# A change to a kernel

A Trainium2 kernel in raw Bass. Each change is traced through the code before it is run; then its result is given, and at the end why.

## The inputs

From the reference program:

~~~python
kernel_name = 'mk_flamingo_gated_d4_seqx_r8_870fe3'
~~~

The reference program's inputs, by name, type and shape:

~~~text
x: float32 [64, 128, 128]
ctx_1024: float32 [64, 120, 128]
mask_1x1xSxS2_ik1: int32 [1, 1, 128, 120]
g_xattn: float32 [4]
g_ffn: float32 [4]
L0_xattn_Wq: float32 [8, 8]
L0_xattn_Wk: float32 [8, 8]
L0_xattn_Wv: float32 [8, 8]
L0_xattn_Wo: float32 [128, 128]
L0_xattn_bo: float32 [128]
L0_ffn_rW1: float32 [64, 128]
L0_ffn_rb1: float32 [64]
L0_ffn_ln_g: float32 [64]
L0_ffn_ln_b: float32 [64]
L0_ffn_rW2: float32 [8, 64]
L0_ffn_rb2: float32 [8]
L0_ffn_qW: float32 [8, 128, 128]
L0_ffn_qb: float32 [8, 128]
L0_ffn_kW: float32 [8, 128, 128]
L0_ffn_kb: float32 [8, 128]
L0_ffn_vW: float32 [8, 128, 128]
L0_ffn_vb: float32 [8, 128]
L0_ffn_oW: float32 [8, 128, 128]
L0_ffn_ob: float32 [8, 128]
L1_xattn_W_out: float32 [128, 128]
L1_ffn_gate_w: float32 [128, 32]
L1_ffn_gate_b: float32 [32]
L1_ffn_w1: float32 [32, 128, 512]
L1_ffn_b1: float32 [32, 512]
L1_ffn_w2: float32 [32, 512, 128]
L1_ffn_b2: float32 [32, 128]
L2_xattn_Wq: float32 [128, 128]
L2_xattn_Wk: float32 [128, 128]
L2_xattn_Wv: float32 [128, 128]
L2_xattn_Wo: float32 [128, 128]
L2_ffn_gate_w: float32 [128, 8]
L2_ffn_w1: float32 [8, 128, 512]
L2_ffn_w2: float32 [8, 512, 128]
L3_xattn_w_sim: float32 [384]
L3_xattn_b_sim: float32 [1]
L3_xattn_W_qv: float32 [512, 128]
L3_xattn_b_qv: float32 [128]
L3_ffn_Win: float32 [128, 64]
L3_ffn_bin_: float32 [64]
L3_ffn_W1: float32 [64, 16]
L3_ffn_b1: float32 [64, 16]
L3_ffn_W2: float32 [64, 16]
L3_ffn_b2: float32 [64]
L3_ffn_Wout: float32 [64, 128]
L3_ffn_bout: float32 [128]
~~~

## The kernel

This version passes the check below. Parts that the changes do not touch are left out, as marked.

~~~python
from contextlib import ExitStack
import concourse.bass as bass
from concourse import mybir
F32 = mybir.dt.float32
F16 = mybir.dt.float16
BF16 = mybir.dt.bfloat16
U32 = mybir.dt.uint32
ALU = mybir.AluOpType
ACT = mybir.ActivationFunctionType
AX = mybir.AxisListType
P = 128
B = 64
S = 128
D = 128
NC = 120
T = B * S
HEADS = 16
HD = D // HEADS
# ... lines 19 to 25 left out
SETS = 4
TERMS = 3
TILE = 64
KROWS = TERMS * 2 * HD
MAXROW = KROWS
def strided(ap, offset, dims):
    return bass.AP(tensor=ap.tensor, offset=offset, ap=dims)
# ... lines 33 to 36 left out
        sb = self.sb
# ... lines 38 to 49 left out
    def sb(self, name, shape, dt=F32, ctx=None):
        return (ctx or self.ctx).enter_context(self.nc.sbuf_tensor(self.unique(name), shape, dt))
# ... lines 52 to 56 left out
    def sem(self, name, ctx):
        s = ctx.enter_context(self.nc.semaphore(name))
        self.numbers.add(s.num)
        return s
# ... lines 61 to 71 left out
        s_x, s_g, s_zero, s_ident = (core.sem(n, ctx) for n in ("li_x", "li_g", "li_zero", "li_ident"))
        s_ctx = [core.sem(f"li_ctx{i}", ctx) for i in range(2)]
        s_tr, s_out = (core.sem(n, ctx) for n in ("li_tr", "li_out"))
# ... lines 75 to 122 left out
def layernorm_transpose(nc, core, name):
# ... lines 124 to 127 left out
    N, PER = B // PARTS, steps // PARTS
    with ExitStack() as ctx:
# ... lines 130 to 135 left out
        s_st, s_ar, s_std, s_rstd, s_xn_dve, s_xn_act, s_tr, s_out = (
            core.sem(f"{name}_{n}", ctx) for n in ("st", "ar", "std", "rstd", "xn_dve", "xn_act", "tr", "out"))
        with nc.Block() as block:
            @block.vector
            def _(dve):
                def moments(part):
                    cols = bass.ds(part * N, N)
# ... lines 143 to 156 left out
                def invert(part):
                    cols = bass.ds(part * N, N)
                    dve.wait_ge(s_std, part + 1)
                    dve.reciprocal(core.rstd[:, cols], std[:, cols]).then_inc(s_rstd, 1)
                    dve.wait_ge(s_rstd, part * 5 + 1)
                    r, t = core.rstd[:, cols], tmp[1][:, cols]
                    dve.scalar_tensor_tensor(t, r, -0.5, r, ALU.mult, ALU.mult).then_inc(s_rstd, 1)
                    dve.wait_ge(s_rstd, part * 5 + 2)
                    dve.tensor_tensor(t, t, tmp[0][:, cols], ALU.mult).then_inc(s_rstd, 1)
                    dve.wait_ge(s_rstd, part * 5 + 3)
                    dve.scalar_tensor_tensor(r, t, 1.5, r, ALU.add, ALU.mult).then_inc(s_rstd, 1)
                    dve.wait_ge(s_rstd, part * 5 + 4)
                    dve.scalar_tensor_tensor(shift[:, cols], core.mean[:, cols], -1.0, r, ALU.mult,
                                             ALU.mult).then_inc(s_rstd, 1)
                    dve.wait_ge(s_rstd, part * 5 + 5)
# ... lines 172 to 201 left out
            def _(act):
                def root(part):
                    act.wait_ge(s_ar, part * 7 + 7)
                    cols = bass.ds(part * N, N)
# ... lines 206 to 210 left out
                def apply(part):
                    act.wait_ge(s_rstd, part * 5 + 5)
                    for k in range(PER):
                        g = part * PER + k
                        act.wait_ge(s_tr, g + 1)
                        for j in range(2, GB):
                            b = g * GB + j
                            ins = act.activation(xn[k % 2][:, j, :], x[:, b, :], ACT.Identity,
                                                 bias=shift[:, bass.ds(b, 1)], scale=core.rstd[:, bass.ds(b, 1)])
# ... lines 220 to 231 left out
def store_output(nc, core, out):
    with ExitStack() as ctx:
        s_st = core.sem("so_store", ctx)
# ... lines 235 to 241 left out
def head_attention(nc, core, name, wq, wk, wv, wo, scale, bias=None, mask=None, ctx_keys=True, experts=1,
                   gate=None, coef=None, sigmoid=False):
    NK = NC if ctx_keys else S
    PAIRS = B // 2
    U = B
    BUFS = 4
    LEAD = BUFS - 1
    UNROLL = 2 * BUFS
    DMAS = 2 + 4
    softmax = not sigmoid
    staged = experts > 1
    krows = KROWS + 1 if softmax and mask is None else KROWS
    x, ident = core.x, core.ident
    with ExitStack() as ctx:
        def sb(n, shape, dt=F32):
            return core.sb(f"{name}_{n}", shape, dt, ctx)
        def sem(n):
            return core.sem(f"{name}_{n}", ctx)
        w_q, w_k, w_v = sb("w_q", [D, D]), sb("w_k", [D, D]), sb("w_v", [D, D])
        w_o = sb("w_o", [P, 2, D])
        if staged:
            next_q, next_k, next_v = sb("next_q", [D, D]), sb("next_k", [D, D]), sb("next_v", [D, D])
            next_o = sb("next_o", [P, 2, D])
        else:
            next_q, next_k, next_v, next_o = w_q, w_k, w_v, w_o
        xs = [sb(f"xs{i}", [D, 2 * S]) for i in range(BUFS)]
        kvs = [sb(f"kvs{i}", [D, 2 * NC]) for i in range(BUFS)] if ctx_keys else xs
        q_half = sb("q_half", [P, 2, 2 * S], F16)
        k_half = sb("k_half", [P, 2, 2 * NK], F16)
# ... lines 271 to 289 stand in the diff
            ones_row = sb("ones_row", [1, NC], BF16)
            maxrow = [sb(f"maxrow{i}", [1, HEADS, S], BF16) for i in range(2)]
        if bias is not None:
            b_q, b_k, b_v = sb("b_q", [P, 1]), sb("b_k", [P, 1]), sb("b_v", [P, 2])
            next_bq, next_bk = (sb("next_bq", [P, 1]), sb("next_bk", [P, 1])) if staged else (b_q, b_k)
        k_dram = nc.dram_tensor(f"{name}_k_dram", (BUFS, TERMS, P, 2 * NK), F16, kind="Internal").ap()
        q_dram = nc.dram_tensor(f"{name}_q_dram", (BUFS, TERMS, P, 2 * S), F16, kind="Internal").ap()
        ps_misc = core.ps(f"{name}_ps_misc", [P, 512], ctx)
        ps_proj = core.ps(f"{name}_ps_proj", [P, 512], ctx)
# ... lines 299 to 328 stand in the diff
                self.u = e * U + k
                self.odd = j % 2
# ... lines 331 to 337 stand in the diff
            def body(e, head, last):
                def at(k, kp, j):
                    s = Slot(e, k, j, head, last)
                    s.pr, s.kp = e * PAIRS + kp, kp
                    slot(s)
# ... lines 343 to 347 left out
                for j in range(UNROLL):
                    at(U - UNROLL + j, PAIRS - BUFS + j // 2, j)
            body(0, True, experts == 1)
            if experts > 2:
                with eng.Fori(1, experts - 1) as e:
# ... lines 353 to 359 stand in the diff
        def pair_index(s):
            return s.kp + LEAD - PAIRS if isinstance(s.kp, int) and s.kp + LEAD >= PAIRS else s.kp + LEAD
        with nc.Block() as block:
            @block.sync
            def _(sp):
                for s in FREE:
                    sp.sem_inc(s, AHEAD[id(s)])
                def load_next(e):
                    sp.dma_start(next_q[:, :], wq[bass.ds(e, 1), :, :].rearrange("a i o -> (a i) o")).then_inc(s_next, 16)
                    sp.dma_start(next_k[:, :], wk[bass.ds(e, 1), :, :].rearrange("a i o -> (a i) o")).then_inc(s_next, 16)
# ... lines 370 to 393 stand in the diff
                        src = k_dram[par].rearrange("a (r h t) n -> h (a r) (t n)", h=2, t=SETS)[h]
                        sp.dma_start(kst[par][TILE * h:TILE * h + KROWS, :, :, :].rearrange("p t i k -> p (t i k)"),
# ... lines 396 to 422 stand in the diff
                    pool.wait_ge(s_pv, cnt(s_pv, pr - LEAD))
                    todo = [(xs, core.xnT, 2 * S)] + ([(kvs, core.ctxT, 2 * NC)] if ctx_keys else [])
                    for dst, src, n in todo:
                        if isinstance(kp, int):
                            plain_copy(dst[par][:, :], src[:, kp * n:(kp + 1) * n]).then_inc(s_xs, 1)
                        else:
                            pool.tensor_copy(dst[par][:, :], src[:, bass.ds(kp * n, n)]).then_inc(s_xs, 1)
                def make_half(pr, src, half, made, low):
                    pool.tensor_tensor(half[:, 0, :], src[:, :], zeros[:, 0:src.shape[1]], ALU.add).then_inc(made, 1)
# ... lines 432 to 438 left out
                def switch_qk(e):
                    pool.wait_ge(s_next, (e + 1) * NEXT)
                    plain_copy(w_q[:, :], next_q[:, :]).then_inc(s_wqk, 1)
                    plain_copy(w_k[:, :], next_k[:, :]).then_inc(s_wqk, 1)
                    plain_copy(b_q[:, :], next_bq[:, :]).then_inc(s_wqk, 1)
                    plain_copy(b_k[:, :], next_bk[:, :]).then_inc(s_wqk, 1)
                for n in range(LEAD):
                    copy_pair(n, n, n)
                if staged:
                    switch_qk(0)
# ... lines 449 to 455 stand in the diff
                        plain_copy(w_o[:, :, :].rearrange("p h d -> p (h d)"),
                                   next_o[:, :, :].rearrange("p h d -> p (h d)")).then_inc(s_wo, 1)
                    if s.scores and s.more and not s.odd:
                        copy_pair(s.pr + LEAD, pair_index(s), (s.j // 2 + LEAD) % BUFS)
                    if staged and s.at(QK_AT) and not s.last:
                        pool.wait_ge(s_qk, (s.e + 1) * PAIRS)
                        pool.wait_ge(s_qke, cnt(s_qke, (s.e + 1) * (2 * PAIRS)))
# ... lines 463 to 470 left out
            def _(pe):
# ... lines 472 to 478 left out
                def project_v(pr, par, projected):
                    pe.wait_ge(s_qke, cnt(s_qke, projected * 2))
                    for i in range(2):
                        mm = pe.matmul(ps_proj[0:NK, i * D:(i + 1) * D], kvs[par][:, i * NK:(i + 1) * NK], w_v[:, :],
                                       start=True, stop=True)
# ... lines 484 to 490 stand in the diff
                    if mask is not None:
                        for h in range(2):
                            pe.matmul(ps_s[:, 512 * h:512 * h + 4 * NK], core.ident_bf[:, :],
                                      strided(maskneg[:, :], 0, [[NC, P], [0, 4], [1, NC]]), start=True, stop=False,
# ... lines 495 to 504 stand in the diff
                                    mm.then_inc(s_score, 1)
                def score_t(u, p, par, i):
                    banks = [ps_st[(2 * p + h) % 3][0:NK, :] for h in range(2)]
                    if p == 0 and softmax:
                        pe.wait_ge(s_negd, cnt(s_negd, (u + 1) * 16))
                    pe.wait_ge(s_prob, cnt(s_prob, u * 4 + p))
                    if mask is not None:
                        for h in range(2):
                            pe.matmul(banks[h], maskneg[:, :],
                                      strided(core.ident_bf[:, :], 0, [[P, P], [0, 4], [1, P]]),
                                      start=True, stop=False, skip_group_check=True)
                    for c in range(2 * p, 2 * p + 2):
# ... lines 517 to 560 stand in the diff
                        mm = pe.matmul(ps_out, src[:, half * S:(half + 1) * S], w_o[:, half, :], start=half == 0,
# ... lines 562 to 580 stand in the diff
                for n in range(LEAD):
                    project_qk(n, n)
                def slot(s):
                    u, i, live = s.u, s.odd, s.live
                    if s.scores and not s.odd:
# ... lines 586 to 611 stand in the diff
                        project_v(s.pr, s.j // 2, s.pr + LEAD if s.more or s.kp + LEAD == PAIRS else experts * PAIRS)
                    if s.scores and s.odd and s.more:
                        if staged and s.at(QK_AT + 2):
                            pe.wait_ge(s_wqk, 4 * (s.e + 2))
                        project_qk(s.pr + LEAD, (s.j // 2 + LEAD) % BUFS)
                    if live[2]:
                        score_t(u - 2, 1, s.buf(2), i)
# ... lines 619 to 626 stand in the diff
                    act.wait_ge(s_qlo, cnt(s_qlo, pr))
                    act.wait_ge(s_klo, cnt(s_klo, pr))
                    for dst, src, b in ((q_full, ps_proj[:, 0:2 * S], 0), (k_full, ps_proj[:, 256:256 + 2 * NK], 1)):
                        if bias is not None:
                            ins = act.activation(dst[:, :], src, ACT.Identity, bias=(b_q, b_k)[b][:, 0:1])
                        else:
                            ins = act.activation(dst[:, :], src, ACT.Copy)
                        ins.then_inc(s_qke, 1)
                def take_v(pr, par):
                    act.wait_ge(s_pv, cnt(s_pv, pr + 1))
# ... lines 637 to 643 stand in the diff
                    if n == 0:
# ... lines 645 to 659 stand in the diff
                        dst = qbd[par][MAXROW:TILE + MAXROW + 1:TILE, :, :, i, :].rearrange("p t s q -> p (t s) q")
                    else:
                        dst = maxrow[i][:, :, :]
                    act.dma_start(dst, negmax[:, :]).then_inc(s_negd, 16)
                for n in range(LEAD):
                    take_qk(n)
                def slot(s):
# ... lines 667 to 684 stand in the diff
                for i in range(BUFS):
                    dve.memset(qbd[i][:, :, :, :, :], 0.0).then_inc(s_clear, 1)
                    if softmax and mask is None:
# ... lines 688 to 704 stand in the diff
                def maxima(u, p, i):
# ... lines 706 to 727 stand in the diff
                    by = gate[:, bass.ds(k * experts + e, 1)] if gate is not None else coef
                    dve.scalar_tensor_tensor(xb, ps_out, by, xb, ALU.mult, ALU.add).then_inc(s_upd, 1)
                def add_folded(e):
                    dve.wait_ge(s_fold, e + 1)
                    dve.tensor_tensor(next_o[0:1, 1, :], next_o[0:1, 1, :], ps_fold, ALU.add).then_inc(s_folded, 1)
                if staged:
# ... lines 734 to 756 stand in the diff
    lead = -(-depth // unroll) * unroll
    for i in range(lead):
        slot(i, i % unroll, lambda d, i=i: 0 <= i - d < n)
    with eng.Fori(lead // unroll, n // unroll) as it:
# ... lines 761 to 765 left out
    def __init__(self, core, name, ctx, ahead=0):
        self.sem, self.ahead = core.sem(name, ctx), ahead
# ... lines 768 to 773 left out
def project_tokens(nc, core, name, srcT, w, M, dst, bias=None):
    GB = 4
    steps = B // GB
    with ExitStack() as ctx:
        w_sb = core.sb("w_sb", [P, P], ctx=ctx)
        b_sb = core.sb("b_sb", [P, 1], ctx=ctx)
        rows = [core.sb(f"rows{i}", [P, GB * S], ctx=ctx) for i in range(2)]
# ... lines 781 to 783 left out
        s_mm, s_rows, s_tr, s_out = (Signal(core, f"{name}_{n}", ctx, a) for n, a in
                                     (("mm", 0), ("rows", 2), ("tr", 2), ("out", 2)))
# ... lines 786 to 835 left out
        s_in, s_tr, s_out = (Signal(core, f"{name}_{n}", ctx, a) for n, a in (("in", 0), ("tr", 2), ("out", 2)))
# ... lines 837 to 862 left out
def top_two(nc, core, name, logits, E, oh, w, rank=None):
    with ExitStack() as ctx:
        desc_i = core.sb("desc_i", [P, E], mybir.dt.int32, ctx)
        desc = core.sb("desc", [P, E], ctx=ctx)
        top = [core.sb(f"top{i}", [P, B], ctx=ctx) for i in range(2)]
# ... lines 868 to 873 left out
        with nc.Block() as block:
# ... lines 875 to 881 left out
            def _(dve):
                done = [0]
# ... lines 884 to 989 left out
def context_attention(nc, core, name, w_out, scale, coef, mix=None):
# ... lines 991 to 995 left out
        probs = [core.sb(f"{name}_probs{i}", [P, GB, P], ctx=ctx) for i in range(2)]
# ... lines 997 to 999 left out
        sums = [core.sb(f"{name}_sums{i}", [P, GB], ctx=ctx) for i in range(2)]
        recip = [core.sb(f"{name}_recip{i}", [P, GB], ctx=ctx) for i in range(2)]
# ... lines 1002 to 1011 left out
        ps_s, ps_t, ps_a, ps_o = ([core.ps(f"{name}_{n}{i}", [P, 512], ctx) for i in range(2)]
                                  for n in ("ps_s", "ps_t", "ps_a", "ps_o"))
        s_w, s_small, s_zero = (core.sem(f"{name}_{n}", ctx) for n in ("w", "small", "zero"))
        s_val = [core.sem(f"{name}_val{i}", ctx) for i in range(4)]
        s_query, s_score, s_max, s_exp, s_rec, s_pn, s_tr, s_pt, s_av, s_at, s_out, s_upd = (
            Signal(core, f"{name}_{n}", ctx, 4) for n in
            ("query", "score", "max", "exp", "rec", "pn", "tr", "pt", "av", "at", "out", "upd"))
# ... lines 1019 to 1190 left out
def best_token_context(nc, core, name, w_sim, w1, b_sim, hc):
    GB = 4
    steps = B // GB
    with ExitStack() as ctx:
        own = core.sb("own", [P, B, 1], ctx=ctx)
        best = core.sb("best", [P, P], ctx=ctx)
        wide = nc.dram_tensor(f"{name}_wide", (B, S), F32, kind="Internal").ap()
# ... lines 1198 to 1203 left out
            top, total, weight = (core.sb(n, [P, 1], ctx=ictx) for n in ("top", "total", "weight"))
# ... lines 1205 to 1302 left out
def dense_experts(nc, core, name, w1_dram, w2_dram, gate):
    GB, CH = 4, F2 // P
# ... lines 1305 to 1312 left out
        s_h, s_rel, s_y, s_upd = (Signal(core, f"{name}_{n}", ctx, a) for n, a in
                                  (("h", 0), ("rel", 4), ("y", 2), ("upd", 3)))
# ... lines 1315 to 1380 left out
    with nc.allow_non_contiguous_dma(reason="a few thousand words of weights, once"):
# ... lines 1382 to 1394 left out
def feature_mlps(nc, core, name, inp, coef, out):
    CHUNK, HALF = 1024, 64
    N = B * S // 2 // CHUNK
# ... lines 1398 to 1409 left out
        ps_s = [core.ps(f"ps_s{i}", [P, CHUNK], ctx) for i in range(2)]
        ps_g = core.ps("ps_g", [P, CHUNK], ctx)
        ps_o = [core.ps(f"ps_o{i}", [P, 4 * D], ctx) for i in range(2)]
        s_diag, s_prep, s_bias, s_s, s_hid, s_byd, s_byp, s_gsb, s_out, s_upd, s_st = (
            core.sem(f"{name}_{n}", ctx) for n in
            ("diag", "prep", "bias", "s", "hid", "byd", "byp", "gsb", "out", "upd", "st"))
# ... lines 1416 to 1464 left out
                def project_out(i, q):
                    pe.wait_ge(s_gsb, i + 1)
                    pe.wait_ge(s_upd, 2 * (i * (PER // 4) + q))
                    for b in range(4):
                        cols = slice((4 * q + b) * S, (4 * q + b + 1) * S)
                        for half in range(2):
                            rows = slice(HALF * half, HALF * half + HALF)
                            mm = pe.matmul(ps_o[half][:, b * D:(b + 1) * D], g[i % 2][rows, cols], w_out[rows, :],
                                           start=True, stop=True)
                    mm.then_inc(s_out, 1)
# ... lines 1475 to 1517 left out
                def update(i, q):
                    k = i * (PER // 4) + q
                    dve.wait_ge(s_out, k + 1)
                    for half in range(2):
                        dve.wait_ge(s_bias, 2 * k + half + 1)
                        for b in range(4):
                            xb = core.x[:, batches(i, q)[half] + b, :]
                            ins = dve.scalar_tensor_tensor(xb, ps_o[half][:, b * D:(b + 1) * D], coef, xb, ALU.mult,
                                                           ALU.add)
                        ins.then_inc(s_upd, 1)
# ... lines 1528 to 1538 left out
def dispatch_tables(nc, core, inp, place, fetch, weight):
    with ExitStack() as ctx:
# ... lines 1541 to 1550 left out
        before = core.sb("before", [P, P], ctx=ctx)
        ones = core.sb("ones", [P, P], ctx=ctx)
        pos, full, row, base = (core.sb(n, [P, B], ctx=ctx) for n in ("pos", "full", "row", "base"))
        N, BANKS = B * E1, B * E1 // 512
# ... lines 1555 to 1611 left out
FILL = 8
# ... lines 1613 to 1665 left out
def expert_mlps(nc, core, name, inp, xe, ye):
    CH, FC, HALF = ROWS1 // P, F1 // P, ROWS1 // 2
    with ExitStack() as ctx:
        rows = [core.sb(f"rows{i}", [P, CH, D], ctx=ctx) for i in range(2)]
# ... lines 1670 to 1681 left out
        s_st = [core.sem(f"{name}_st{i}", ctx) for i in range(2)]
        s_tr, s_xT, s_h, s_gelu, s_y, s_out = (Signal(core, f"{name}_{n}", ctx, a) for n, a in (
            ("tr", 2), ("xT", 2), ("h", 8), ("gelu", 8), ("y", 4), ("out", 3)))
# ... lines 1685 to 1788 left out
        s_upd = Signal(core, "ga_upd", ctx, 3)
# ... lines 1790 to 1830 left out
def routed_experts(nc, core, inp):
    xe = nc.dram_tensor("f1_xe", (E1 * ROWS1, D), F32, kind="Internal").ap()
# ... lines 1833 to 1847 left out
        core = Core(nc, ctx)
        core.inp = inp
# ... lines 1850 to 1899 left out
def output_rows(np, wo, bo=None):
# ... lines 1901 to 2003 left out
~~~

## The check

Each version is built for the chip and then run in the instruction-level simulator with its race detector on. The run must end, and the outputs must be finite and agree with the reference within bounds. A version can fail by a data race, a semaphore race, a deadlock, NaN or inf, wrong values, a read of memory that it has not written, or a refusal by the build. The simulator fills memory that was never written with NaN and refuses most reads of bytes that still belong to an earlier tile. The race detector takes semaphore waits and drains, with what follows from them, as order. Queue order serves between TensorE's matmuls and transposes, except in the row-tile case below; on another engine it does not order a compute instruction's write after an earlier compute instruction's read, whatever the distance. It also counts as data races, when nothing orders them, two engines on one PSUM bank and 32-partition quadrant, reads included; two matmuls from different row tiles of one tiling mode into one bank and quadrant; and two Pool instructions in which different Q7 cores both read or both write the same 16 partitions, the cores being counted from each operand's start partition. A wait on an engine's compute instruction covers its earlier compute instructions. Most reads of SBUF or PSUM bytes last written under another tensor's name are refused, padding included.

## Change 1, to the kernel above

~~~diff
--- before.py
+++ after.py
@@ -271,19 +271,17 @@
         zeros = sb("zeros", [P, 2 * S])
         q_full, k_full = sb("q_full", [P, 2 * S]), sb("k_full", [P, 2 * NK])
         kst = [sb(f"kst{i}", [P, SETS, 2, NK], F16) for i in range(BUFS)]
-        qbd = [sb(f"qbd{i}", [P, SETS, 2, 2, S], F16) for i in range(BUFS)]
+        qbd = [sb(f"qbd{i}", [P, 2, SETS, 2, S], F16) for i in range(BUFS)]
         vpad = [[sb(f"vpad{i}{j}", [P, SETS, 4, 32]) for j in range(2)] for i in range(BUFS)]
         probs = [sb(f"probs{i}", [P, SETS, 4 * S]) for i in range(2)]
-        o_sb = [sb(f"o_sb{i}", [P, 2 * S]) for i in range(2)]
+        o_sb = [sb(f"o_sb{i}", [P, 2 * S]) for i in range(4)]
         if softmax:
             rowmax = [sb(f"rowmax{i}", [P, HEADS]) for i in range(2)]
             negmax = sb("negmax", [HEADS, S], BF16 if mask is not None else F16)
-            sums = sb("sums", [P, S])
-            recip = sb("recip", [P, S])
-            is_sum = sb("is_sum", [P, 2])
-            sum_last = sb("sum_last", [P, 32])
-            o_norm = sb("o_norm", [P, 2 * S])
-            spread = sb("spread", [P, 2, P])
+            sums = [sb(f"sums{i}", [P, S]) for i in range(2)]
+            recip = [sb(f"recip{i}", [P, S]) for i in range(2)]
+            o_norm = [sb(f"o_norm{i}", [P, 2 * S]) for i in range(2)]
+            unit_row = sb("unit_row", [1, S])
         if mask is not None:
             maskraw = sb("maskraw", [P, NC], mybir.dt.int32)
             maskneg = sb("maskneg", [P, NC], BF16)
@@ -299,30 +297,35 @@
         ps_po = core.ps(f"{name}_ps_o", [P, 512], ctx)
         ps_s = core.ps(f"{name}_ps_s", [P, 1024], ctx)
         ps_st = [core.ps(f"{name}_ps_st{i}", [P, 512], ctx) for i in range(3)]
-        ps_fold, ps_mt, ps_out = ps_misc[0:1, 0:D], ps_misc[0:HEADS, 256:384], ps_misc[:, 384:512]
-        ps_o, ps_sum = ps_po[:, 0:2 * S], ps_po[:, 2 * S:4 * S]
+        ps_fold, ps_out = ps_misc[0:1, 0:D], ps_misc[:, 384:512]
+        ps_o, ps_mt = ps_po[:, 0:2 * S], ps_po[0:HEADS, 2 * S:3 * S]
         s_const, s_zero, s_clear, s_ones, s_mask = (sem(n) for n in ("const", "zero", "clear", "ones", "mask"))
-        s_next, s_wqk, s_wv, s_wo, s_fold, s_folded = (sem(n) for n in ("next", "wqk", "wv", "wo", "fold", "folded"))
+        s_next, s_next_o, s_wqk, s_wv, s_wo, s_fold, s_folded = (
+            sem(n) for n in ("next", "next_o", "wqk", "wv", "wo", "fold", "folded"))
         s_xs, s_qk, s_qke, s_qhi, s_khi, s_qlo, s_klo, s_bounce = (
             sem(n) for n in ("xs", "qk", "qke", "qhi", "khi", "qlo", "klo", "bounce"))
         s_stack = [sem(f"stack{i}") for i in range(BUFS)]
         s_pv, s_v, s_score, s_max, s_mt, s_neg, s_negd, s_st, s_prob = (
             sem(n) for n in ("pv", "v", "score", "max", "mt", "neg", "negd", "st", "prob"))
-        s_av, s_sumc, s_o, s_rec, s_sum, s_norm, s_out, s_upd = (
-            sem(n) for n in ("av", "sumc", "o", "rec", "sum", "norm", "out", "upd"))
+        s_av, s_o, s_rec, s_mul, s_norm, s_out, s_upd = (sem(n) for n in ("av", "o", "rec", "mul", "norm", "out", "upd"))
+        s_sums = [sem(f"sums{i}") for i in range(2)]
+        s_turn = sem("turn")
         AHEAD = {id(s_qke): 2, id(s_qlo): 1, id(s_klo): 1, id(s_bounce): 1, id(s_pv): 4, id(s_v): 6, id(s_max): 2,
-                 id(s_mt): 2, id(s_neg): 1, id(s_negd): 1, id(s_st): 32, id(s_prob): 9, id(s_av): 8, id(s_sumc): 1,
-                 id(s_o): 1, id(s_rec): 1, id(s_sum): 1, id(s_norm): 3, id(s_out): 3, id(s_upd): 6}
-        FREE = (s_qke, s_qlo, s_klo, s_bounce, s_pv, s_v, s_max, s_mt, s_neg, s_negd, s_st, s_prob, s_av, s_sumc, s_o,
-                s_rec, s_sum, s_norm, s_out, s_upd)
+                 id(s_mt): 2, id(s_neg): 1, id(s_negd): 1, id(s_st): 32, id(s_prob): 9, id(s_av): 8,
+                 id(s_o): 4, id(s_rec): 3, id(s_norm): 4, id(s_out): 4, id(s_upd): 8}
+        FREE = (s_qke, s_qlo, s_klo, s_bounce, s_pv, s_v, s_max, s_mt, s_neg, s_negd, s_st, s_prob, s_av, s_o,
+                s_rec, s_norm, s_out, s_upd)
         def cnt(s, n):
             return n + AHEAD[id(s)]
-        CONST = 32 * softmax + 16 * (mask is not None)
-        NEXT = 16 * (4 if bias is None else 7)
-        CLEARS = 4 * BUFS if softmax and mask is None else 3 * BUFS
-        ONES = 2 + 4 * BUFS
+        CONST = 16
+        ZEROS = 1 + softmax + (mask is not None)
+        NEXT = 16 * (3 if bias is None else 5)
+        NEXT_O = 16 * (SETS + 1 if bias is None else 2 * SETS + 1)
+        CLEARS = (4 * BUFS if softmax and mask is None else 3 * BUFS) + (1 if bias is None else 2)
+        ONES = 4 * BUFS
         n_xs = 2 if ctx_keys else 1
-        FOLD_AT, QK_AT, V_AT, LOAD_AT, WO_AT = U - 8, U - 2 * LEAD - 1, U - 2, 6, 4
+        LAST = 7
+        QK_AT, V_AT, FOLD_AT, WO_AT, LOAD_AT, LOAD_O_AT = U - 2 * LEAD - 1, U - 2, U - 2, LAST - 1, 5, U - 8
         class Slot:
             def __init__(self, e, k, j, head, last, scores=True):
                 self.e, self.k, self.j, self.scores, self.last = e, k, j, scores, last
@@ -331,7 +334,7 @@
                 static = isinstance(k, int)
                 self.at = (lambda n: static and k == n)
                 self.more = not (last and static and k // 2 + LEAD >= PAIRS)
-                self.live = [((not head or not static or k >= lag) and (scores or k - U < lag)) for lag in range(6)]
+                self.live = [((not head or not static or k >= lag) and (scores or k - U < lag)) for lag in range(LAST + 1)]
             def buf(self, lag):
                 return ((self.j - lag) % UNROLL) // 2
         def steps(eng, slot):
@@ -353,7 +356,7 @@
                     body(e, False, False)
             if experts > 1:
                 body(experts - 1, False, True)
-            for j in range(5):
+            for j in range(LAST):
                 s = Slot(experts - 1, U + j, j, False, True, scores=False)
                 s.pr, s.kp = experts * PAIRS + j // 2, PAIRS + j // 2
                 slot(s)
@@ -370,24 +373,32 @@
                     if bias is not None:
                         sp.dma_start(next_bq[:, :], bias[0][bass.ds(e, 1), :].rearrange("a n -> n a")).then_inc(s_next, 16)
                         sp.dma_start(next_bk[:, :], bias[1][bass.ds(e, 1), :].rearrange("a n -> n a")).then_inc(s_next, 16)
-                        sp.dma_start(b_v[:, :], bias[2][bass.ds(e, 1), :, :].rearrange("a p h -> (a p) h")
-                                     ).then_inc(s_next, 16)
                     sp.dma_start(next_v[:, :], wv[bass.ds(e, 1), :, :].rearrange("a i o -> (a i) o")).then_inc(s_next, 16)
-                    sp.dma_start(next_o[:, :, :], wo[bass.ds(e, 1), :, :, :].rearrange("a h p n -> (a p) h n")
-                                 ).then_inc(s_next, 16)
+                def load_output_rows(e, sets):
+                    for t in sets:
+                        rows, side = (slice(HD * t, P), 0) if t < 3 else (slice(24, P), 1)
+                        src = wo[bass.ds(e, 1), side, :, :].rearrange("a (s r) n -> (a s) r n", s=4)
+                        r = HD * t if t < 3 else 24
+                        sp.dma_start(next_o[t::4, t % 2, :], src[:, r:r + HD, :]).then_inc(s_next_o, 16)
+                def load_output_bias(e):
+                    sp.dma_start(next_o[0:1, 1, :], wo[bass.ds(e, 1), 1, 0, :]).then_inc(s_next_o, 16)
+                def load_value_bias(e, sets):
+                    for t in sets:
+                        r, side = (HD * t, 0) if t < 3 else (24, 1)
+                        src = bias[2][bass.ds(e, 1), :, side].rearrange("a (s r) -> (a s) r", s=4)
+                        with nc.allow_non_contiguous_dma(reason="a few words per expert"):
+                            sp.dma_start(b_v[t::4, t % 2:t % 2 + 1], src[:, r:r + HD]).then_inc(s_next_o, 16)
                 load_next(0)
-                if softmax:
-                    sp.dma_start(spread[:, :, :], core.inp["spread"]).then_inc(s_const, 16)
-                    sp.dma_start(is_sum[:, :], core.inp["is_sum"]).then_inc(s_const, 16)
                 if mask is not None:
                     sp.dma_start(maskraw[:, :], mask).then_inc(s_const, 16)
-                def stack_pair(pr, par):
+                def write_pair(pr, par):
                     sp.wait_ge(s_qlo, cnt(s_qlo, pr + 1))
                     sp.wait_ge(s_klo, cnt(s_klo, pr + 1))
                     sp.dma_start(k_dram[par, 0:2].rearrange("a p n -> p a n"), k_half[:, :, :]).then_inc(s_bounce, 16)
                     sp.dma_start(k_dram[par, 2], k_half[:, 0, :]).then_inc(s_bounce, 16)
                     sp.dma_start(q_dram[par, 1:3].rearrange("a p n -> p a n"), q_half[:, :, :]).then_inc(s_bounce, 16)
                     sp.dma_start(q_dram[par, 0], q_half[:, 0, :]).then_inc(s_bounce, 16)
+                def stack_pair(pr, par):
                     sp.wait_ge(s_bounce, cnt(s_bounce, (pr + 1) * 64))
                     sp.wait_ge(s_st, cnt(s_st, (pr - BUFS + 1) * 8))
                     for h in range(2):
@@ -396,27 +407,56 @@
                                      src).then_inc(s_stack[par], 16)
                     for s in range(4):
                         half, row = s // 2, TILE * (s % 2)
-                        src = q_dram[par].rearrange("a (d s t) n -> s (a d) t n", s=4, t=SETS)[s]
-                        sp.dma_start(qbd[par][row + half:row + KROWS:2, :, half, :, :].rearrange("p t i q -> p t (i q)"),
+                        src = q_dram[par].rearrange("a (d s t) n -> s (a d) (t n)", s=4, t=SETS)[s]
+                        sp.dma_start(qbd[par][row + half:row + KROWS:2, half, :, :, :].rearrange("p t i q -> p (t i q)"),
                                      src).then_inc(s_stack[par], 16)
+                def move_sums(u, i, n):
+                    sp.wait_ge(s_o, cnt(s_o, u + 1))
+                    sp.sem_inc(s_turn, 1)
+                    sp.wait_ge(s_rec, cnt(s_rec, u - 1))
+                    sp.dma_start(sums[i][0::2, :], o_sb[n][1::2, 0:S]).then_inc(s_sums[i], 16)
+                    sp.dma_start(sums[i][1::2, :], o_sb[n][0::2, S:2 * S]).then_inc(s_sums[i], 16)
                 sp.wait_ge(s_clear, CLEARS)
+                load_output_rows(0, range(SETS))
+                load_output_bias(0)
+                if bias is not None:
+                    load_value_bias(0, range(SETS))
                 for n in range(LEAD):
-                    stack_pair(n, n)
+                    write_pair(n, n)
+                    if n < LEAD - 1:
+                        stack_pair(n, n)
                 def slot(s):
+                    if s.live[4] and softmax:
+                        move_sums(s.u - 4, s.odd, (s.j - 4) % 4)
                     if staged and s.at(LOAD_AT) and not s.last:
                         sp.wait_ge(s_wqk, (s.e + 1) * 4)
                         sp.wait_ge(s_wv, s.e + 1)
+                        sp.sem_inc(s_turn, 1)
+                        load_next(s.e + 1)
+                    if staged and s.at(LOAD_O_AT) and not s.last:
                         sp.wait_ge(s_wo, s.e + 1)
-                        load_next(s.e + 1)
+                        sp.sem_inc(s_turn, 1)
+                        load_output_rows(s.e + 1, (0, 1))
+                    if staged and s.at(LOAD_O_AT + 1) and not s.last:
+                        load_output_rows(s.e + 1, (2, 3))
+                    if staged and s.at(LOAD_O_AT + 2) and not s.last:
+                        load_output_bias(s.e + 1)
+                        load_value_bias(s.e + 1, (0, 1))
+                    if staged and s.at(LOAD_O_AT + 3) and not s.last:
+                        load_value_bias(s.e + 1, (2, 3))
+                    if s.scores and not s.odd and (s.more or s.kp + LEAD == PAIRS):
+                        stack_pair(s.pr + LEAD - 1, (s.j // 2 + LEAD - 1) % BUFS)
                     if s.odd and s.scores and s.more:
-                        stack_pair(s.pr + LEAD, (s.j // 2 + LEAD) % BUFS)
+                        write_pair(s.pr + LEAD, (s.j // 2 + LEAD) % BUFS)
                 steps(sp, slot)
             @block.gpsimd
             def _(pool):
                 pool.memset(zeros[:, :], 0.0).then_inc(s_zero, 1)
+                if softmax:
+                    pool.memset(unit_row[:, :], 1.0).then_inc(s_zero, 1)
                 if mask is not None:
                     pool.memset(ones_row[:, :], 1.0).then_inc(s_zero, 1)
-                pool.wait_ge(s_zero, 1)
+                pool.wait_ge(s_zero, ZEROS)
                 def plain_copy(dst, src):
                     return pool.tensor_tensor(dst, src, zeros[:, 0:src.shape[1]], ALU.add)
                 def copy_pair(pr, kp, par):
@@ -449,7 +489,17 @@
                     plain_copy(w_v[:, :], next_v[:, :]).then_inc(s_wv, 1)
                 for n in range(LEAD):
                     make_halves(n)
+                def normalise(u, i, n):
+                    pool.wait_ge(s_rec, cnt(s_rec, u + 1))
+                    pool.wait_ge(s_out, cnt(s_out, u - 1))
+                    pool.tensor_tensor(o_norm[i][:, :].rearrange("p (h q) -> p h q", h=2),
+                                       o_sb[n][:, :].rearrange("p (h q) -> p h q", h=2),
+                                       recip[i][:, :].unsqueeze(1).to_broadcast([P, 2, S]), ALU.mult).then_inc(s_mul, 1)
+                    pool.wait_ge(s_mul, u + 1)
+                    pool.tensor_tensor(o_norm[i][0:1, S:2 * S], unit_row[:, :], zeros[0:1, 0:S], ALU.add).then_inc(s_norm, 1)
                 def slot(s):
+                    if s.live[6] and softmax:
+                        normalise(s.u - 6, s.odd, (s.j - 6) % 4)
                     if staged and s.at(WO_AT) and s.scores:
                         pool.wait_ge(s_out, cnt(s_out, s.e * U))
                         pool.wait_ge(s_folded, s.e + 1)
@@ -484,7 +534,7 @@
                     mm.then_inc(s_pv, 1)
                 def transpose_maxima(u, i):
                     pe.wait_ge(s_max, cnt(s_max, (u + 1) * 2))
-                    pe.wait_ge(s_upd, cnt(s_upd, u - 4))
+                    pe.wait_ge(s_o, cnt(s_o, u - 2))
                     pe.transpose(ps_mt, rowmax[i][:, :], ident[:, :]).then_inc(s_mt, 1)
                 def score(u, p, par, i):
                     pe.wait_ge(s_max, cnt(s_max, u * 2 + p))
@@ -495,10 +545,10 @@
                                       skip_group_check=True)
                     for c in range(2 * p, 2 * p + 2):
                         for half in range(2):
-                            col = (2 * (c % 2) + half) * NK
+                            col = (2 * half + c % 2) * NK
                             for h in range(2):
                                 rows = slice(TILE * h, TILE * h + KROWS)
-                                mm = pe.matmul(ps_s[:, 512 * h + col:512 * h + col + NK], qbd[par][rows, c, half, i, :],
+                                mm = pe.matmul(ps_s[:, 512 * h + col:512 * h + col + NK], qbd[par][rows, half, c, i, :],
                                                kst[par][rows, c, i, :], start=mask is None, stop=True,
                                                skip_group_check=mask is not None)
                                 if c % 2 == 1 and half == 1:
@@ -517,44 +567,32 @@
                         cols = slice((c % 2) * 2 * S, (c % 2 + 1) * 2 * S)
                         for h in range(2):
                             rows = slice(TILE * h, TILE * h + krows)
-                            mm = pe.matmul(banks[h][:, cols], kst[par][rows, c, i, :], qbd[par][rows, c, :, i, :],
+                            mm = pe.matmul(banks[h][:, cols], kst[par][rows, c, i, :], qbd[par][rows, :, c, i, :],
                                            start=mask is None, stop=mask is None, skip_group_check=mask is not None)
                             if mask is None and c % 2 == 1:
                                 mm.then_inc(s_st, 1)
                     if mask is not None:
                         for h in range(2):
-                            pe.matmul(banks[h], ones_row[:, :], maxrow[i][:, 8 * h + 4 * p:8 * h + 4 * p + 4, :],
-                                      start=False, stop=True, skip_group_check=True).then_inc(s_st, 1)
-                def weigh(u, pair, par, i):
+                            top = maxrow[i][:, 8 * h:8 * h + 8, :].rearrange("a (s c) q -> a c s q", s=2)
+                            pe.matmul(banks[h], ones_row[:, :], top[:, 2 * p:2 * p + 2, :, :], start=False, stop=True,
+                                      skip_group_check=True).then_inc(s_st, 1)
+                def weigh(u, pair, par, i, after):
                     pe.wait_ge(s_v, cnt(s_v, (pair + 1) * 2))
                     pe.wait_ge(s_o, cnt(s_o, u))
-                    if softmax:
-                        pe.wait_ge(s_norm, cnt(s_norm, u))
+                    if after is not None:
+                        pe.wait_ge(s_neg, cnt(s_neg, after))
                     for c in range(SETS):
                         if c % 2 == 0:
                             pe.wait_ge(s_prob, cnt(s_prob, u * 4 + c + 2))
-                        cols = slice(0, S) if c < 3 else slice(S, 2 * S)
+                        cols = slice((c % 2) * S, (c % 2 + 1) * S)
                         for s in range(4):
                             part = (2 * (c % 2) + s // 2) * S
                             mm = pe.matmul(ps_o[32 * s:32 * s + 32, cols], vpad[par][i][0:NK, c, s, :],
                                            probs[i][0:NK, 2 * (c // 2) + s % 2, part:part + S], start=c == 0, stop=c == 3,
                                            skip_group_check=True)
-                    if softmax:
-                        for s in range(4):
-                            part = (2 + s // 2) * S
-                            mm = pe.matmul(ps_o[32 * s:32 * s + 32, 0:S], sum_last[0:NK, :],
-                                           probs[i][0:NK, 2 + s % 2, part:part + S], start=False, stop=True,
-                                           skip_group_check=True)
                     mm.then_inc(s_av, 1)
-                def spread_sums(u):
-                    pe.wait_ge(s_rec, cnt(s_rec, u + 1))
-                    pe.wait_ge(s_o, cnt(s_o, u + 1))
-                    for half in range(2):
-                        mm = pe.matmul(ps_sum[:, half * S:(half + 1) * S], spread[:, half, :], recip[:, :],
-                                       start=True, stop=True)
-                    mm.then_inc(s_sum, 1)
-                def project_out(u, i):
-                    src, ready = (o_norm, s_norm) if softmax else (o_sb[i], s_o)
+                def project_out(u, i, n):
+                    src, ready = (o_norm[i], s_norm) if softmax else (o_sb[n], s_o)
                     pe.wait_ge(ready, cnt(ready, u + 1))
                     pe.wait_ge(s_upd, cnt(s_upd, u))
                     for half in range(2):
@@ -562,19 +600,19 @@
                                        stop=half == 1)
                     mm.then_inc(s_out, 1)
                 def fold_bias(e):
-                    pe.wait_ge(s_next, (e + 1) * NEXT)
+                    pe.wait_ge(s_next_o, (e + 1) * NEXT_O)
                     for half in range(2):
                         mm = pe.matmul(ps_fold, b_v[:, half:half + 1], next_o[:, half, :], start=half == 0,
                                        stop=half == 1)
                     mm.then_inc(s_fold, 1)
                 pe.wait_ge(s_clear, CLEARS)
                 if softmax:
-                    pe.wait_ge(s_const, CONST)
                     pe.wait_ge(s_ones, ONES)
                 if mask is not None:
-                    pe.wait_ge(s_zero, 2)
+                    pe.wait_ge(s_zero, ZEROS)
                     pe.wait_ge(s_mask, 1)
                 pe.wait_ge(s_next, NEXT)
+                pe.wait_ge(s_next_o, NEXT_O)
                 if staged:
                     fold_bias(0)
                     pe.wait_ge(s_wqk, 4)
@@ -586,26 +624,23 @@
                         pe.wait_ge(s_stack[s.j // 2], (s.pr - s.j // 2) * (4 * DMAS) + 16 * DMAS)
                     if live[1] and softmax:
                         transpose_maxima(u - 1, 1 - i)
-                    if staged and s.at(FOLD_AT) and not s.last:
-                        fold_bias(s.e + 1)
                     if s.scores and softmax:
                         score(u, 0, s.j // 2, i)
-                    if live[4] and softmax:
-                        spread_sums(u - 4)
-                    if live[5]:
-                        if live[1] and softmax:
-                            pe.wait_ge(s_neg, cnt(s_neg, u))
-                        if staged and s.at(FOLD_AT) and not s.last:
+                    if live[7]:
+                        if staged and s.at(7):
+                            pe.wait_ge(s_wo, s.e + 1)
+                        if staged and s.at(FOLD_AT + 1) and not s.last:
                             pe.wait_ge(s_folded, s.e + 2)
-                        if staged and s.at(5):
-                            pe.wait_ge(s_wo, s.e + 1)
-                        project_out(u - 5, 1 - i)
+                        project_out(u - 7, 1 - i, (s.j - 7) % 4)
+                    if staged and s.at(FOLD_AT) and not s.last:
+                        pe.wait_ge(s_upd, cnt(s_upd, u - 6))
+                        fold_bias(s.e + 1)
+                    if live[3]:
+                        weigh(u - 3, s.pr - 2 + i, s.buf(3), 1 - i, u if live[1] and softmax else None)
                     if s.scores and softmax:
                         score(u, 1, s.j // 2, i)
                     if live[2]:
                         score_t(u - 2, 0, s.buf(2), i)
-                    if live[3]:
-                        weigh(u - 3, s.pr - 2 + i, s.buf(3), 1 - i)
                     if s.scores and not s.odd:
                         if staged and s.at(0):
                             pe.wait_ge(s_wv, s.e + 1)
@@ -619,8 +654,6 @@
                 steps(pe, slot)
             @block.scalar
             def _(act):
-                if softmax:
-                    act.wait_ge(s_const, CONST)
                 act.wait_ge(s_clear, CLEARS)
                 def take_qk(pr):
                     act.wait_ge(s_qk, pr + 1)
@@ -637,7 +670,7 @@
                     act.wait_ge(s_av, cnt(s_av, (pr - BUFS + 1) * 2))
                     for i in range(2):
                         src = ps_proj[0:NK, i * D:(i + 1) * D].rearrange("p (t s d) -> p t s d", t=SETS, s=4)
-                        dst = strided(vpad[par][i][:, :, :, :], 0, [[512, NK], [136, SETS], [32, 4], [1, HD]])
+                        dst = strided(vpad[par][i][:, :, :, :], 0, [[512, NK], [129, SETS], [32, 4], [4, HD]])
                         act.activation(dst, src, ACT.Copy).then_inc(s_v, 1)
                 def exponents(u, n, i):
                     act.wait_ge(s_st, cnt(s_st, u * 4 + n + 1))
@@ -645,15 +678,11 @@
                         act.wait_ge(s_av, cnt(s_av, u - 1))
                     act.activation(probs[i][0:NK, n, :], ps_st[n % 3][0:NK, :], ACT.Sigmoid if sigmoid else ACT.Exp,
                                    scale=scale).then_inc(s_prob, 1)
-                def take_o(u, i):
+                def take_o(u, n):
                     act.wait_ge(s_av, cnt(s_av, u + 1))
                     done = s_norm if softmax else s_out
-                    act.wait_ge(done, cnt(done, u - 1))
-                    if softmax:
-                        act.wait_ge(s_rec, cnt(s_rec, u))
-                        act.activation(sums[:, :], ps_o[:, 0:S], ACT.Identity, bias=is_sum[:, 1:2],
-                                       scale=is_sum[:, 0:1]).then_inc(s_sumc, 1)
-                    act.activation(o_sb[i][:, :], ps_o, ACT.Copy).then_inc(s_o, 1)
+                    act.wait_ge(done, cnt(done, u - 3))
+                    act.activation(o_sb[n][:, :], ps_o, ACT.Copy).then_inc(s_o, 1)
                 def place_maxima(u, par, i):
                     act.wait_ge(s_neg, cnt(s_neg, u + 1))
                     if mask is None:
@@ -667,18 +696,18 @@
                     u, i, live = s.u, s.odd, s.live
                     if live[1] and softmax:
                         place_maxima(u - 1, s.buf(1), 1 - i)
+                    if live[3]:
+                        take_o(u - 3, (s.j - 3) % 4)
                     if live[2]:
                         exponents(u - 2, 0, i)
                         exponents(u - 2, 1, i)
-                    if live[3]:
-                        take_o(u - 3, 1 - i)
-                    if live[2]:
-                        exponents(u - 2, 2, i)
-                        exponents(u - 2, 3, i)
                     if s.scores and not s.odd:
                         take_v(s.pr, s.j // 2)
                     if s.scores and s.odd and s.more:
                         take_qk(s.pr + LEAD)
+                    if live[2]:
+                        exponents(u - 2, 2, i)
+                        exponents(u - 2, 3, i)
                 steps(act, slot)
             @block.vector
             def _(dve):
@@ -688,17 +717,16 @@
                         dve.memset(kst[i][:, :, :, :], 1.0).then_inc(s_clear, 1)
                     for j in range(2):
                         dve.memset(vpad[i][j][:, :, :, :], 0.0).then_inc(s_clear, 1)
+                dve.memset(next_o[:, :, :], 0.0).then_inc(s_clear, 1)
+                if bias is not None:
+                    dve.memset(b_v[:, :], 0.0).then_inc(s_clear, 1)
                 if softmax:
-                    dve.memset(sum_last[:, :], 0.0).then_inc(s_ones, 1)
-                    dve.wait_ge(s_ones, 1)
-                    dve.memset(sum_last[:, 27:28], 1.0).then_inc(s_ones, 1)
                     dve.wait_ge(s_clear, CLEARS)
                     for i in range(BUFS):
                         for j in range(2):
-                            dve.memset(strided(vpad[i][j][:, :, :, :], 24, [[512, P], [129, 3], [32, 4]]), 1.0
-                                       ).then_inc(s_ones, 1)
-                            dve.memset(strided(vpad[i][j][:, :, :, :], 384, [[512, P], [32, 4]]), 1.0
-                                       ).then_inc(s_ones, 1)
+                            for first in (1, 128):
+                                dve.memset(strided(vpad[i][j][:, :, :, :], first, [[512, P], [258, 2], [32, 4], [4, HD]]), 1.0
+                                           ).then_inc(s_ones, 1)
                 if mask is not None:
                     dve.wait_ge(s_const, CONST)
                     dve.tensor_scalar(maskneg[:, :], maskraw[:, :], 0.0, MASKED, ALU.is_equal, ALU.mult).then_inc(s_mask, 1)
@@ -706,22 +734,17 @@
                     dve.wait_ge(s_score, u * 4 + 2 * p + 2)
                     if p == 0:
                         dve.wait_ge(s_mt, cnt(s_mt, u - 1))
-                    dve.tensor_reduce(rowmax[i][:, :].rearrange("q (h n) -> q h n", h=2)[:, :, 4 * p:4 * p + 4],
-                                      ps_s[:, :].rearrange("q (h c) -> q h c", h=2)[:, :, 0:4 * NK]
-                                      .rearrange("q h (n k) -> q h n k", n=4), AX.X, ALU.max).then_inc(s_max, 1)
+                    dve.tensor_reduce(strided(rowmax[i][:, :], 2 * p, [[HEADS, P], [8, 2], [4, 2], [1, 2]]),
+                                      strided(ps_s[:, :], 0, [[1024, P], [512, 2], [2 * NK, 2], [NK, 2], [1, NK]]),
+                                      AX.X, ALU.max).then_inc(s_max, 1)
                 def negate(u):
                     dve.wait_ge(s_mt, cnt(s_mt, u + 1))
                     dve.wait_ge(s_negd, cnt(s_negd, u * 16))
                     dve.tensor_scalar(negmax[:, :], ps_mt, -1.0, None, ALU.mult).then_inc(s_neg, 1)
-                def invert(u):
-                    dve.wait_ge(s_sumc, cnt(s_sumc, u + 1))
-                    dve.wait_ge(s_sum, cnt(s_sum, u))
-                    dve.reciprocal(recip[:, :], sums[:, :]).then_inc(s_rec, 1)
-                def normalise(u, i):
-                    dve.wait_ge(s_sum, cnt(s_sum, u + 1))
-                    dve.wait_ge(s_o, cnt(s_o, u + 1))
-                    dve.wait_ge(s_out, cnt(s_out, u))
-                    dve.tensor_tensor(o_norm[:, :], o_sb[i][:, :], ps_sum, ALU.mult).then_inc(s_norm, 1)
+                def invert(u, half, i):
+                    dve.wait_ge(s_sums[i], half * 32 + 32)
+                    dve.wait_ge(s_norm, cnt(s_norm, u - 1))
+                    dve.reciprocal(recip[i][:, :], sums[i][:, :]).then_inc(s_rec, 1)
                 def update(u, k, e):
                     dve.wait_ge(s_out, cnt(s_out, u + 1))
                     xb = x[:, k, :]
@@ -734,23 +757,21 @@
                     add_folded(0)
                 def slot(s):
                     u, i, live = s.u, s.odd, s.live
-                    if staged and s.at(FOLD_AT) and not s.last:
-                        add_folded(s.e + 1)
                     if live[1] and softmax:
                         negate(u - 1)
                     if s.scores and softmax:
                         maxima(u, 0, i)
-                    if live[4] and softmax:
-                        normalise(u - 4, i)
-                    if live[5]:
-                        if isinstance(s.k, int) and s.k < 5:
-                            update(u - 5, s.k + U - 5, s.e - 1)
+                    if live[7]:
+                        if isinstance(s.k, int) and s.k < 7:
+                            update(u - 7, s.k + U - 7, s.e - 1)
                         else:
-                            update(u - 5, s.k - 5, s.e)
+                            update(u - 7, s.k - 7, s.e)
+                    if staged and s.at(FOLD_AT) and not s.last:
+                        add_folded(s.e + 1)
                     if s.scores and softmax:
                         maxima(u, 1, i)
-                    if live[3] and softmax:
-                        invert(u - 3)
+                    if live[5] and softmax:
+                        invert(u - 5, s.pr - 3 + i, 1 - i)
                 steps(dve, slot)
                 dve.wait_ge(s_upd, cnt(s_upd, experts * U))
 def skewed(eng, n, depth, unroll, slot):
~~~

### Trace

1. The hunks, in order.
- Buffers: `qbd` becomes [P, half, set, i, S]. `o_sb` goes to 4; `sums`, `recip` and `o_norm` go to 2. `unit_row` is new; `spread`, `is_sum` and `sum_last` go.
- PSUM: `ps_mt` moves into the bank of `ps_o`; `ps_sum` goes.
- Semaphores: new `s_next_o`, `s_mul`, `s_sums[2]`, `s_turn`; new AHEAD values and constants; lags run to 7.
- SP: output rows and value bias are loaded by set; `write_pair` and `stack_pair` are split; `move_sums` is new.
- Pool: `normalise`. PE: column order, `weigh`, fold and transpose waits. ACT: `vpad` layout, `take_o`, order. DVE: memsets, `maxima`, `invert`, `update` lag 7.

2. Does the maximum order still agree? Scores go to column `(2*half + c%2)*NK`. The reduction writes rowmax column 8h+4half+2p+c%2, that is 8h+4half+c. `qbd[..., :, :, i, :]` flattened gives half*4+c, the same. The strides 1024 and 256 merge (4*256). With a mask, `"a (s c) q -> a c s q"` then `2*p:2*p+2` gives c, half, q, as in the score_t columns. The reduction has four free dims, which fits the 4-D operand layout in the Trainium skill's SBUF page. Orders agree.

3. Stack DMA: the source `(t n)` is contiguous and the destination for one half is 4*2*128 contiguous elements. Rows row+half to row+48 by 2 give 24, matching 3*8 in the source. Six DMAs per pair remain, 96 per use of `s_stack`.

4. Value layout. Values go to 129t+32s+4d: set t, output row 32s+4d+t. Columns are `(c%2)*S`. Ones from 1: set 0 row 1 mod 4, set 2 (258 further) row 3. From 128: set 1 row 0, set 3 row 2. So half 0 holds value 0, sum 0, value 2, sum 2; half 1 holds sum 1, value 1, sum 3, value 3.
`sums[0::2]` takes rows 1::2 of half 0 and `sums[1::2]` takes rows 0::2 of half 1, so each row gets the sum of its own value. All are positive.

5. Weights: `next_o[t::4, t % 2, :]` is 32 rows from 4 groups of 8, in order 8s+d, matching 32s+4d+t. The old set 3 sat at 3*136 = 384+24, matching r=24, side 1. Other rows are zeroed by the new memset, so sum rows add nothing. Row 0 of half 1 holds the bias row, and `normalise` puts 1.0 there, as sum/sum did. In the sigmoid form that row of `o_sb` is 0, as before. The DMA sides differ in shape ([32,128] and [4,8,128]); the passing `negmax` DMA has that too ([16,S] into [2,8,S]), and the partition stays dim 0 on the SBUF side.

6. Counts. NEXT is q, k, two biases, v: 5, or 3. NEXT_O is 4+1+4=9, or 5. ONES is 4*2*2=16=4*BUFS. CLEARS gains the memset of `next_o` and that of `b_v`. SP waits for CLEARS before loading either. ZEROS covers the unit row. `s_const` is waited on only with a mask: 16. These agree.

7. Does `weigh` accumulate rightly with `start=c == 0`? By the Trainium skill's PSUM page the first matmul clears the bits of the whole bank in its quadrant. So c=1 on half 1 overwrites, then c=2 and c=3 add. The transpose in the same bank would break this if it fell inside the group; it is issued at the head of the slot, outside the group.

8. Can `ps_po` collide? Slot 10: `transpose_maxima(9)` waits for `s_o` 7, so take_o(6) is done. Weigh(7) waits for `s_neg` 10, so negate(9) has read. take_o(7) waits for that weigh. Transpose(10) waits for maxima(10), which follows negate(9) on DVE. Tail j=0 still has live[1]; later trips have no negate outstanding. Head: transpose(1) at slot 2 waits for maxima(1,1), which covers negate(0). Closed.

9. The new ring. u=9, n=1, i=1: take_o waits for norm 6, so normalise(5) freed `o_sb[1]`, and that normalise came after its sum DMAs landed. `move_sums(9)` waits for `s_o` 10 and rec 8, so invert(7) has read `sums[1]`. Invert waits for 4*32+32=160 on `s_sums[1]`: five uses (1,3,5,7,9) of 32. The argument `s.pr-3+i` at slot 14 is 7-3=4, correct. At slot 5 it is 2-3+1=0, for u=0. `recip[1]` waits for norm 8, so normalise(7) is done. Normalise waits for out 8, so project(7) is done, then waits on `s_mul` before writing the ones row. Its read of `o_sb` follows `s_o` through SP, DMA and DVE. The minimum waits with AHEAD are 1 or more and at most the initial value.

10. Is the second DMA pair on one `s_sums` able to fill an earlier wait? It is issued only after `s_rec`, which follows that wait. `s_turn` is only incremented, never waited on. Closed.

11. Split stacking. SP: write 0, stack 0, write 1, stack 1, write 2; slot 0 stacks 2, slot 1 writes 3, slot 2 stacks 3. Each `s_bounce` wait of (pr+1)*64 has exactly that many DMAs issued. The last: kp=28 odd writes 31, kp=29 even stacks 31 through `kp + LEAD == PAIRS`. The DRAM slot of pair pr-4 was waited for by PE before project_qk(pr), which feeds `s_qlo`.

12. Expert changes. WO_AT=6: pool waits for all old projects, PE slot 6 issues the last of them, and PE waits for `s_wo` at slot 7, the first new project. LOAD_O_AT=56 waits for `s_wo`, which follows `s_folded`, so `next_o` and `b_v` are free. Fold at 62 waits for update(u-7), done before add_folded on DVE; the project at 63 waits for `s_folded`. `load_next` at 5 waits for wqk and wv. No overlap of `ps_misc` accesses.

13. Deadlock? DVE slot U ends on invert(U-5), needing SP slot U-1, which needs take_o(U-5) (ACT slot U-2) and invert(U-7). It also needs normalise(U-7), pool slot U-1. PE slot U needs DVE negate(U-1) and maxima, both ahead of that invert. ACT take_o(U-3) needs weigh(U-3), issued before score_t(U-2). take_v and take_qk before exponents 2 and 3 match PE, which projects before score_t(·,1). Every edge points to an earlier place. Tail: live[7] at j=0..6 reaches U-1, and `update` uses k-7.

14. SBUF growth is about 3 KiB. The Pool operands are SBUF, starting at partition 0; the broadcast of `recip` is a step of 0 on a read.

15. Nothing found stays open. The riskiest access is the transpose into the bank of `ps_o`, closed by `pe.wait_ge(s_o, cnt(s_o, u - 2))` and by the `s_neg` wait in `weigh`. The forecast is a pass.

Verdict before the run: it passes the check (chance of passing: 83 in 100).

### Result

The version passed the check. It also gave the right result on a Trainium2 chip.

## Why change 1 passed

A near version produced NaN or inf:

~~~text
NonfiniteError: x0_recip0 has 8192 nonfinite elements, 25%
~~~

From that version to this one (the hunks that bear on the fault; 9 others are left out):

~~~diff
--- before.py
+++ after.py
@@ -581,5 +589,5 @@
                             part = (2 * (c % 2) + s // 2) * S
                             mm = pe.matmul(ps_o[32 * s:32 * s + 32, cols], vpad[par][i][0:NK, c, s, :],
-                                           probs[i][0:NK, 2 * (c // 2) + s % 2, part:part + S], start=c < 2, stop=c >= 2,
+                                           probs[i][0:NK, 2 * (c // 2) + s % 2, part:part + S], start=c == 0, stop=c == 3,
                                            skip_group_check=True)
                     mm.then_inc(s_av, 1)
~~~

The easiest place to break is the rewritten `weigh`. Before the change half 0 took sets 0 to 2 and half 1 took set 3. Now `cols = slice((c % 2) * S, (c % 2 + 1) * S)` interleaves two groups in one bank and quadrant. The Trainium skill's PSUM page gives the rule: a first matmul clears the written bits of the whole bank in its quadrants, and a later matmul overwrites where the bit is clear.

With `start=c == 0` nothing clears after set 0. Set 1 finds clear bits and overwrites, then sets 2 and 3 add.

The near version had `start=c < 2`. Set 1 cleared half 0's bits, so set 2 overwrote set 0. Set 2's weights are zero at rows 0 and 1 mod 4, so value 0 and sum 0 became zero. `o_sb[n][1::2, 0:S]` carries rows 1 mod 4 to every fourth row of `sums`, and `reciprocal` gives inf there. That is 32 of 128 rows, the message's 25%. The message's count of 8192 fits too: 32 rows of 128 are 4096 elements, and `normalise` reads `recip` through `.to_broadcast([P, 2, S])`, which gives the factor of two (8192 of 32768).

The transpose into the same bank clears bits too; it is issued outside the group, and the `s_o` and `s_neg` waits keep its accesses apart.

The trace in hindsight. The forecast was right. Step 7 decided it: it asked whether `start=c == 0` accumulates across two halves and answered with the bank-wide clearing of bits, which is exactly what the near version broke. Step 4 supplied the row layout that ties a lost set 0 to zero sums. Step 15 ranked the transpose into the `ps_o` bank as the riskiest access; its waits hold as step 8 counted them. The simulator's pass settles the ring, split stacking and slot order there. The correct chip result shows that this version ran correctly there.

To carry over. When a change interleaves accumulation groups by column within one PSUM bank and quadrant, check that only the first matmul issued there carries the start flag, and trace which rows a second start would lose.
